# A change to a kernel

A Trainium2 kernel in Tile for eight cores. Each change is traced through the code before it is run; then its result is given, and at the end why.

## The inputs

From the reference program:

~~~python
kernel_name = 'mk_early_fusion_d1_tok_img768_r4_cf69c9'
~~~

The reference program's inputs, by name, type and shape, before any split over the cores:

~~~text
x: bfloat16 [128, 3, 224, 224]
txt: bfloat16 [128, 77, 192]
L0_tok_W: bfloat16 [192, 768]
L0_tok_b: bfloat16 [192]
L0_tok_pos: bfloat16 [1, 196, 192]
L0_attn_theta: bfloat16 [96]
L0_attn_W_combine: bfloat16 [192, 96]
L0_ffn_router_w: bfloat16 [192, 4]
L0_ffn_router_b: bfloat16 [4]
L0_ffn_w1: bfloat16 [4, 192, 192]
L0_ffn_b1: bfloat16 [4, 192]
L0_ffn_w2: bfloat16 [4, 192, 192]
L0_ffn_b2: bfloat16 [4, 192]
~~~

## The kernel

This version passes the check below.

~~~python
import math
import numpy as np
from concourse import bass, mybir
from concourse.libnrt import CoreAddress, get_fabric, logical_to_physical_core_id
BF = mybir.dt.bfloat16
F32 = mybir.dt.float32
I32 = mybir.dt.int32
ALU = mybir.AluOpType
ACTF = mybir.ActivationFunctionType
PE = mybir.EngineType.PE
POOL = mybir.EngineType.Pool
SP = mybir.EngineType.SP
ACT = mybir.EngineType.Activation
NI = 16
GI = 4
NG = NI // GI
NT = 2 * GI + 1
S = 274
SP_ = 278
RO, T0, T1 = 0, 18, 146
TOFF = (T0, T1)
HST = 2 * S
STR = 4 * HST + SP_
BW = STR // 5
RND = 12582912.0
TWO_PI = 6.283185
BIG = 1.0e30
PIECES = [(g_, tuple(range(GI)), 0, NT) for g_ in range(NG - 1)] + [(NG - 1, (0, 1, 2), 0, 6), (NG - 1, (3, 4), 6, NT)]
def input_shard_spec():
    b = ("core_a", "core_b", "hbm")
    return {"x": (b, None, None, None), "txt": (b, None, None)}
def _route(arm):
    tgt = arm.logical - arm.logical % 8
    phys = logical_to_physical_core_id(tgt % 128, arm.node_id_4)
    dst = CoreAddress.from_physical(phys)
    mask = get_fabric().get_dma_mask(arm.pa.rid, int(arm.pa.se_id), dst.rid, int(dst.se_id))
    return dst.pnc, dst.rid, mask
def _arm_of(arm, r):
    base = arm.logical - arm.logical % 8
    return [a for a in (type(arm)(k, n=128) for k in range(128)) if a.logical == base + r][0]
def kernel(tc, ins, outs):
    nc = tc.nc
    out = outs[0]
    x, txt = ins["x"], ins["txt"]
    v, s, g, t = nc.vector, nc.scalar, nc.gpsimd, nc.tensor
    from contextlib import ExitStack
    es = ExitStack()
    with es:
        P = lambda name, bufs, **k: es.enter_context(tc.tile_pool(name=name, bufs=bufs, **k))
        cp = P("const", 1)
        xp = P("xp", 4)
        hp = P("hp", 2)
        vp = P("vp", 2)
        wk = P("wk", 2)
        ep = P("ep", 2)
        fp = P("fp", 1)
        dp = P("dram", 1, space=bass.MemoryType.DRAM)
        pss = P("pss", 2, space=bass.MemoryType.PSUM)
        psm = P("psm", 2, space=bass.MemoryType.PSUM)
        def mtile(shape, dt=F32):
            return psm.tile(shape, dt, name="m", tag="m")
        def stile():
            return pss.tile([128, 3, 512], F32, name="sc", tag="sc")
        rv = [dp.tile([7, len(im), 273, 192], BF, name=f"rv{c}") for c, (gi, im, k0, k1) in enumerate(PIECES)]
        wnat = cp.tile([128, 2, 768], BF, name="wnat")
        W = ins["L0_tok_W"]
        nc.sync.dma_start(out=wnat[:, 0, :], in_=W[0:128, :])
        nc.sync.dma_start(out=wnat[0:64, 1, :], in_=W[128:192, :])
        def inline(name, arr):
            tb = nc.inline_tensor(np.ascontiguousarray(arr.astype(np.float32)))
            tl = cp.tile(list(arr.shape), BF, name=name)
            g.dma_start(out=tl[:], in_=tb[:])
            return tl
        ident = inline("ident", np.eye(128))
        sel = np.zeros((128, GI, 128))
        for b in range(GI):
            for j in range(4):
                for i in range(17):
                    sel[32 * b + i, b, 32 * j + i] = 1
        sel = inline("sel", sel)
        bd = np.zeros((128, 3, 4, 9))
        for j in range(4):
            bd[32 * j:32 * j + 32, :, j, :] = 1
        bd = inline("bd", bd.reshape(128, 108))
        mk = np.zeros((96, 4))
        for p in range(96):
            mk[p, (p // 8) % 4] = 1
        mkr = inline("mkr", np.repeat(mk, 32, axis=1).reshape(96, 4, 32))
        mkt = nc.inline_tensor(np.ascontiguousarray(mk.astype(np.float32)))
        mask4 = cp.tile([96, 4], F32, name="mask4")
        halfpi = cp.tile([128, 1], F32, name="halfpi")
        v.memset(halfpi[:], math.pi / 2)
        xts, hG = {}, {}
        def load_txt(gi, q=nc.sync):
            hg = hp.tile([128, NT, 192], BF, name="hg", bufs=3)
            g.memset(hg[:, 8, :], 0.0)
            for b in range(GI):
                q.dma_start(out=hg[32 * b:32 * b + 17, 8, :], in_=txt[gi * GI + b, 60:77, :])
            for b in range(GI):
                q = nc.sync
                q.dma_start(out=hg[98:128, 2 * b:2 * b + 2, :], in_=txt[gi * GI + b, 0:60, :].rearrange("(p j) d -> p j d", j=2))
            hG[gi] = hg
        def load_img(im):
            xt = xp.tile([96, 3137], BF, name="xt")
            src = x[im].rearrange("c (h p) w -> c p h w", p=16)
            for c in range(3):
                nc.sync.dma_start(out=xt[16 * c:16 * c + 16, 1:3137].rearrange("p (h w) -> p h w", h=14), in_=src[c])
            for c in range(3):
                nc.sync.dma_start(out=xt[48 + 16 * c:64 + 16 * c, 0:3136].rearrange("p (h w) -> p h w", h=14), in_=src[c])
            xts[im] = xt
        warm = cp.tile([128, 512], BF, name="warm")
        v.memset(warm[:], 0.0)
        wps = mtile([128, 512])
        def keep_warm(n):
            for _ in range(n):
                t.matmul(wps[:], warm[:, 0:128], warm[:], start=True, stop=True)
        load_img(0)
        posb = cp.tile([98, 2, 192], F32, name="posb")
        pos_t = cp.tile([98, 2, 192], BF, name="pos_t")
        nc.scalar.dma_start(out=pos_t[:], in_=ins["L0_tok_pos"][0].rearrange("(p j) d -> p j d", j=2))
        b_t = cp.tile([98, 192], BF, name="b_t")
        nc.scalar.dma_start(out=b_t[:], in_=ins["L0_tok_b"][None, :].broadcast_to([98, 192]))
        th = cp.tile([128, 96], BF, name="th")
        nc.scalar.dma_start(out=th[:], in_=ins["L0_attn_theta"][None, :].broadcast_to([128, 96]))
        load_txt(0, nc.scalar)
        nc.sync.dma_start(out=mask4[:], in_=mkt[:])
        for im in range(1, GI):
            load_img(im)
        wcn = cp.tile([128, 2, 96], BF, name="wcn")
        nc.sync.dma_start(out=wcn[:, 0, :], in_=ins["L0_attn_W_combine"][0:128, :])
        nc.sync.dma_start(out=wcn[0:64, 1, :], in_=ins["L0_attn_W_combine"][128:192, :])
        keep_warm(10)
        wp = cp.tile([128, 2, 8, 2, 48], BF, name="wp")
        for k, n in ((0, 128), (1, 64)):
            for par in range(2):
                v.tensor_copy(wp[0:n, k, :, par, :], wnat[0:n, k, :].rearrange("h (q m r) -> h r m q", m=8, r=2)[:, par])
        wt = cp.tile([96, 8, 192], BF, name="wt")
        for mh in range(2):
            for k, n, o in ((0, 128, 0), (1, 64, 128)):
                ps = mtile([96, 4, n], BF)
                for m in range(4):
                    t.transpose(ps[:, m, :], wp[0:n, k, 4 * mh + m, :, :].rearrange("h r q -> h (r q)"), ident[0:n, 0:n])
                v.tensor_copy(wt[:, 4 * mh:4 * mh + 4, o:o + n], ps[:])
        v.tensor_tensor(posb[:], pos_t[:], b_t[:, None, :].broadcast_to([98, 2, 192]), op=ALU.add)
        def reduce_turns(u, f, tmp):
            v.tensor_scalar(tmp, u, 0.25, RND, op0=ALU.add, op1=ALU.add)
            v.scalar_tensor_tensor(f, tmp, RND, u, op0=ALU.subtract, op1=ALU.subtract, reverse1=True)
        ct = cp.tile([128, 96], BF, name="ct")
        thu = cp.tile([128, 96], F32, name="thu")
        thw = cp.tile([128, 96], F32, name="thw")
        thf = cp.tile([128, 96], F32, name="thf")
        rwa = cp.tile([128, 4], BF, name="rwa")
        rwb = cp.tile([128, 4], BF, name="rwb")
        rb = cp.tile([128, 4], BF, name="rb")
        w1a = cp.tile([128, 4, 192], BF, name="w1a")
        w1b = cp.tile([128, 4, 192], BF, name="w1b")
        w2c = cp.tile([128, 6, 192], BF, name="w2c")
        b2a = cp.tile([128, 192], BF, name="b2a")
        wcT = cp.tile([96, 192], BF, name="wcT")
        atRs = [cp.tile([128, 96], BF, name=f"atR{i}") for i in range(2)]
        dpads = [cp.tile([128, NT, 128], BF, name=f"dpad{i}") for i in range(2)]
        zps = [cp.tile([128, NT, 256], BF, name=f"zp{i}") for i in range(2)]
        def load_consts():
            w1 = ins["L0_ffn_w1"]
            g.memset(rwb[64:128], 0.0)
            g.memset(w1b[64:128], 0.0)
            g.memset(w1b[64:68], -BIG)
            g.memset(b2a[:], 0.0)
            for i in range(2):
                g.memset(atRs[i][:], 0.0)
                g.memset(dpads[i][:], 0.0)
                g.memset(zps[i][:, :, 192:256], 0.0)
            nc.sync.dma_start(out=rwa[:], in_=ins["L0_ffn_router_w"][0:128, :])
            nc.sync.dma_start(out=rwb[0:64], in_=ins["L0_ffn_router_w"][128:192, :])
            nc.sync.dma_start(out=rb[:], in_=ins["L0_ffn_router_b"][None, :].broadcast_to([128, 4]))
            nc.sync.dma_start(out=w1a[:], in_=w1[:, 0:128, :].rearrange("e k h -> k e h"))
            nc.sync.dma_start(out=w1b[0:64], in_=w1[:, 128:192, :].rearrange("e k h -> k e h"))
            for e in range(4):
                nc.sync.dma_start(out=w1b[64 + e:65 + e, e, :], in_=ins["L0_ffn_b1"][e:e + 1, :])
            nc.sync.dma_start(out=w2c[:], in_=ins["L0_ffn_w2"].rearrange("e h d -> (e h) d").rearrange("(c k) d -> k c d", k=128))
            nc.sync.dma_start(out=b2a[64:68, :], in_=ins["L0_ffn_b2"][:, :])
        def wc_prep():
            ps = mtile([96, 192], BF)
            t.transpose(ps[:, 0:128], wcn[:, 0, :], ident[:])
            t.transpose(ps[:, 128:192], wcn[0:64, 1, :], ident[0:64, 0:64])
            v.tensor_copy(wcT[:], ps[:])
        def bn(st, src, k):
            v.bn_stats(st[:, k, :], src[:, k, :])
        def ln_stats(st, a0, a1):
            n = a1 - a0
            mvt = wk.tile([128, 6, NT], F32, name="mv", tag="mv", bufs=3)
            mean, var, y, a, d, rs = (mvt[:, i, 0:n] for i in range(6))
            st = st[:, a0:a1]
            me, mo = st[:, :, 1], st[:, :, 4]
            v.tensor_tensor(d, me, mo, op=ALU.subtract)
            v.tensor_tensor(var, st[:, :, 2], st[:, :, 5], op=ALU.add)
            v.scalar_tensor_tensor(d, d, 0.25, d, op0=ALU.mult, op1=ALU.mult)
            v.tensor_scalar(var, var, 1.0 / 192, 1e-5, op0=ALU.mult, op1=ALU.add)
            v.tensor_tensor(var, var, d, op=ALU.add)
            v.tensor_tensor(mean, me, mo, op=ALU.add)
            v.tensor_single_scalar(y.bitcast(I32), var.bitcast(I32), 1, op=ALU.logical_shift_right)
            v.tensor_scalar_mul(mean, mean, 0.5)
            v.tensor_scalar(y.bitcast(I32), y.bitcast(I32), -1.0, float(0x5F3759DF), op0=ALU.mult, op1=ALU.add)
            for _ in range(2):
                v.scalar_tensor_tensor(a, y, -0.5, y, op0=ALU.mult, op1=ALU.mult)
                v.tensor_tensor(a, a, var, op=ALU.mult)
                v.scalar_tensor_tensor(y, a, 1.5, y, op0=ALU.add, op1=ALU.mult)
            return mean, y, rs
        VG, ST = {}, {}
        def start_group(gi):
            va = vp.tile([128, NT, 12, 9], BF, name="va")
            g.memset(va[:, :, :, 8:9], 1.0)
            qq = vp.tile([128, NT, 128], BF, name="qq")
            g.memset(qq[:, :, 96:128], 0.0)
            qT = vp.tile([96, GI, SP_], BF, name="qT")
            g.memset(qT[:, :, S:SP_], 0.0)
            qM = vp.tile([96, GI, 4, SP_], BF, name="qM")
            qR = vp.tile([96, GI, 128], BF, name="qR")
            vb = vp.tile([128, GI, 108], BF, name="vb")
            VG[gi] = (va, qq, qT, qM, qR, vb)
        def st_of(gi):
            if gi not in ST:
                ST[gi] = wk.tile([128, NT, 6], F32, name="sta", tag="sta", bufs=3)
                bn(ST[gi], hG[gi], 8)
            return ST[gi]
        XR = {}
        def xcopy(im):
            if im >= NI:
                return
            xr = xp.tile([96, 1600], BF, name="xr", bufs=3)
            g.memset(xr[:, 1568:1600], 0.0)
            g.tensor_copy(xr[:, 0:1568].rearrange("q (m j p) -> q m j p", m=8, j=2), xts[im][:, 1:3137].rearrange("q (p j m r) -> q r m j p", j=2, m=8, r=2)[:, 0])
            XR[im] = xr
        def embed_halves(im):
            gi, b = im // GI, im % GI
            def half(j):
                def f():
                    ps, xr, hg = mtile([128, 192]), XR[im], hG[gi]
                    for m in range(8):
                        c0 = 196 * m + 98 * j
                        t.matmul(ps[:], xr[:, c0:c0 + 128], wt[:, m, :], start=(m == 0), stop=(m == 7))
                    v.tensor_tensor(hg[0:98, 2 * b + j, :], ps[0:98], posb[:, j, :], op=ALU.add)
                    bn(st_of(gi), hg, 2 * b + j)
                    if j == 1:
                        xcopy(im + 2)
                return f
            return [half(0), half(1)]
        def embed(im):
            for h in embed_halves(im):
                h()
        def ln_cos_a(gi, a0, a1):
            hg = hG[gi]
            mean, y, rs = ln_stats(st_of(gi), a0, a1)
            n = a1 - a0
            v.tensor_scalar_mul(rs, y, 1.0 / (2 * math.pi))
            u = wk.tile([128, NT, 96], F32, name="u", bufs=1)
            w = wk.tile([128, NT, 96], F32, name="w", bufs=1)
            for k in range(n):
                v.tensor_scalar(u[:, k, :], hg[:, a0 + k, 0:96], mean[:, k:k + 1], rs[:, k:k + 1], op0=ALU.subtract, op1=ALU.mult)
            f = wk.tile([128, NT, 96], F32, name="f", bufs=1)
            reduce_turns(u[:, 0:n], f[:, 0:n], w[:, 0:n])
            return f
        def ln_cos_b(gi, a0, a1, f):
            n = a1 - a0
            va, qq = VG[gi][:2]
            c = wk.tile([128, NT, 96], BF, name="c", bufs=1)
            s.activation(c[:, 0:n], f[:, 0:n], ACTF.Sin, bias=halfpi[:], scale=TWO_PI)
            v.tensor_tensor(qq[:, a0:a1, 0:96], c[:, 0:n], ct[:, None, :].broadcast_to([128, n, 96]), op=ALU.mult)
            g.tensor_copy(va[:, a0:a1, :, 0:8], qq[:, a0:a1, 0:96].rearrange("p n (h d) -> p n h d", d=8))
        def prep_vb(gi):
            va, vb = VG[gi][0], VG[gi][5]
            ps = mtile([128, GI, 108])
            for b in range(GI):
                t.matmul(ps[:, b, :], sel[:, b, :], va[:, 8, :, :].rearrange("p h d -> p (h d)"), start=True, stop=True, skip_group_check=True)
            v.tensor_tensor(vb[:], ps[:], bd[:, None, :].broadcast_to([128, GI, 108]), op=ALU.mult)
        def prep(gi, b0, n, eng):
            va, qq, qT, qM, qR, vb = VG[gi]
            ps = mtile([128, n, SP_], BF)
            for i in range(n):
                b = b0 + i
                for k, o, w_, idn in ((8, RO, 18, ident[:, 32 * b:32 * b + 18]), (2 * b, T0, 128, ident[:]), (2 * b + 1, T1, 128, ident[:])):
                    t.transpose(ps[:, i, o:o + w_], qq[:, k, :], idn)
            v.tensor_copy(qT[:, b0:b0 + n, 0:S], ps[0:96, :, 0:S])
            eng.tensor_tensor(qR[:, b0:b0 + n].rearrange("p n (j k) -> p n j k", j=4), qT[:, b0:b0 + n, None, 0:32].broadcast_to([96, n, 4, 32]), mkr[:, None].broadcast_to([96, n, 4, 32]), op=ALU.mult)
            for j in range(4):
                v.tensor_scalar_mul(qM[:, b0:b0 + n, j, :], qT[:, b0:b0 + n], mask4[:, j:j + 1])
        def scores(im, k, E):
            gi, b = im // GI, im % GI
            va, qq, qT, qM, qR, vb = VG[gi]
            sc = stile()
            lo, hi = BW * k, BW * (k + 1)
            segs = []
            for j in range(4):
                for tt in range(2):
                    a0 = HST * j + S * tt
                    segs.append((a0, a0 + S, j, tt))
            segs.append((4 * HST, STR, None, None))
            for a0, a1, j, tt in segs:
                a, e = max(lo, a0), min(hi, a1)
                if a >= e:
                    continue
                for gr in range(3):
                    rows = slice(32 * gr, 32 * gr + 32)
                    if j is None:
                        w_ = qR[rows, b, :]
                    else:
                        w_ = qM[rows, b, j, TOFF[tt]:TOFF[tt] + 128]
                    t.matmul(sc[:, gr, a - lo:e - lo], w_, qT[rows, b, a - a0:e - a0], start=True, stop=True, skip_group_check=True)
            s.activation(E[:, :, lo:hi], sc[:, :, 0:BW], ACTF.Exp, scale=1.0 / math.sqrt(8.0))
        def tail_thunks(im, E, h2, atR, st2):
            gi, b = im // GI, im % GI
            box = {}
            def pv(si):
                def f():
                    va, vb = VG[gi][0], VG[gi][5]
                    so = (T0, T1, RO)[si]
                    ps = mtile([128, 108])
                    for gr in range(3):
                        t.matmul(ps[:, 36 * gr:36 * gr + 36], E[:, gr, 4 * HST + so:4 * HST + so + 128], vb[:, b, 36 * gr:36 * gr + 36], start=(gr == 0), stop=False, skip_group_check=True)
                        for j in range(4):
                            hd = 4 * gr + j
                            for tt in range(2):
                                o = HST * j + S * tt + so
                                t.matmul(ps[:, 9 * hd:9 * hd + 9], E[:, gr, o:o + 128], va[:, 2 * b + tt, hd, :], start=False, stop=(gr == 2 and j == 3 and tt == 1), skip_group_check=True)
                    n = 128 if si < 2 else 17
                    pvh = ps[0:n].rearrange("p (h d) -> p h d", d=9)
                    rc = wk.tile([128, 12], F32, name="rc", bufs=4)
                    v.reciprocal(rc[0:n], pvh[:, :, 8])
                    if si == 0:
                        box["at"] = wk.tile([128, 2, 96], BF, name="at")
                    dst = box["at"][:, si, :] if si < 2 else atR[32 * b:32 * b + 17]
                    v.tensor_tensor(dst.rearrange("p (h d) -> p h d", d=8), pvh[:, :, 0:8], rc[0:n, :, None].broadcast_to([n, 12, 8]), op=ALU.mult)
                return f
            def c():
                ps = mtile([96, 2, 128], BF)
                for j in range(2):
                    t.transpose(ps[:, j, :], box["at"][:, j, :], ident[:])
                aT = wk.tile([96, 2, 128], BF, name="aT")
                v.tensor_copy(aT[:], ps[:])
                box["aT"] = aT
            def d():
                ps = mtile([128, 2, 192])
                for j in range(2):
                    t.matmul(ps[:, j, :], box["aT"][:, j, :], wcT[:], start=True, stop=True, skip_group_check=True)
                v.tensor_tensor(h2[:, 2 * b:2 * b + 2, :], ps[:], hG[gi][:, 2 * b:2 * b + 2, :], op=ALU.add)
                bn(st2, h2, 2 * b)
                bn(st2, h2, 2 * b + 1)
            return [pv(0), pv(1), c, pv(2), d]
        def attn_rem(gi, h2, atR, st2):
            ps = mtile([96, 128], BF)
            t.transpose(ps[:], atR[:], ident[:])
            aT = wk.tile([96, 128], BF, name="aTr")
            v.tensor_copy(aT[:], ps[:])
            ps = mtile([128, 192])
            t.matmul(ps[:], aT[:], wcT[:], start=True, stop=True)
            v.tensor_tensor(h2[:, 8, :], ps[:], hG[gi][:, 8, :], op=ALU.add)
            bn(st2, h2, 8)
        def ffn_thunks(pi, h2, st2):
            gi, ims, a0, a1 = PIECES[pi]
            n = a1 - a0
            z = zps[pi % 2]
            dpad = dpads[pi % 2]
            box = {}
            pre, mid, post = [], [], []
            def p0():
                mean, y, rs = ln_stats(st2, a0, a1)
                for k in range(n):
                    v.tensor_scalar(z[:, k, 0:192], h2[:, a0 + k, :], mean[:, k:k + 1], y[:, k:k + 1], op0=ALU.subtract, op1=ALU.mult)
                hz = fp.tile([128, NT, 192], BF, name="hz", bufs=2)
                g.tensor_tensor(hz[:, 0:n], h2[:, a0:a1], z[:, 0:n, 0:192], op=ALU.add)
                box["hz"] = hz
                box["za"] = fp.tile([128, NT, 128], BF, name="za", bufs=2)
                box["zb"] = fp.tile([128, NT, 128], BF, name="zb", bufs=2)
            pre.append(p0)
            def ptr(k0, m, which):
                def f():
                    ps = mtile([128, 8, 128], BF)
                    for k in range(m):
                        t.transpose(ps[:, k, :], z[:, k0 + k, 128 * which:128 * which + 128], ident[:])
                    dst = box["zb"] if which else box["za"]
                    v.tensor_copy(dst[:, k0:k0 + m, :], ps[:, 0:m, :])
                return f
            for which in range(2):
                for k0 in range(0, n, 5):
                    pre.append(ptr(k0, min(5, n - k0), which))
            def router():
                za, zb = box["za"], box["zb"]
                lp = mtile([128, NT, 4])
                for k in range(n):
                    t.matmul(lp[:, k, :], za[:, k, :], rwa[:], start=True, stop=False, skip_group_check=True)
                    t.matmul(lp[:, k, :], zb[:, k, :], rwb[:], start=False, stop=True, skip_group_check=True)
                lgt = fp.tile([128, NT, 4], F32, name="lg")
                lg = lgt[:, 0:n]
                v.tensor_tensor(lg, lp[:, 0:n], rb[:, None, :].broadcast_to([128, n, 4]), op=ALU.add)
                mx = fp.tile([128, NT], F32, name="mx")
                v.tensor_reduce(mx[:, 0:n], lg, axis=mybir.AxisListType.X, op=ALU.max)
                get = fp.tile([128, NT, 4], F32, name="ge")
                ge = get[:, 0:n]
                v.tensor_tensor(ge, lg, mx[:, 0:n, None].broadcast_to([128, n, 4]), op=ALU.is_ge)
                v.tensor_copy(dpad[:, 0:n, 64:65], ge[:, :, 0:1])
                for e in range(1, 4):
                    v.tensor_tensor(dpad[:, 0:n, 64 + e:65 + e], ge[:, :, e - 1:e], ge[:, :, e:e + 1], op=ALU.is_lt)
                    if e < 3:
                        v.tensor_tensor(ge[:, :, e:e + 1], ge[:, :, e - 1:e], ge[:, :, e:e + 1], op=ALU.max)
            pre.append(router)
            def onehot(k0, m):
                def f():
                    ps = mtile([128, 8, 128], BF)
                    for k in range(m):
                        t.transpose(ps[:, k, :], dpad[:, k0 + k, :], ident[:])
                    v.tensor_copy(box["zb"][64:68, k0:k0 + m, :], ps[64:68, 0:m, :])
                return f
            for k0 in range(0, n, 5):
                pre.append(onehot(k0, min(5, n - k0)))
            w1af = w1a[:].rearrange("p e h -> p (e h)")
            w1bf = w1b[:].rearrange("p e h -> p (e h)")
            def f1(c):
                def f():
                    if c == 0:
                        box["gT"] = fp.tile([128, 6, NT * 128], BF, name="gT")
                    zaf = box["za"][:].rearrange("p n k -> p (n k)")
                    zbf = box["zb"][:].rearrange("p n k -> p (n k)")
                    sc = stile()
                    scf = sc[:].rearrange("p a b -> p (a b)")
                    N = 128 * n
                    for zf, wf, st_ in ((zaf, w1af, True), (zbf, w1bf, False)):
                        for o in range(0, N, 512):
                            e = min(o + 512, N)
                            t.matmul(scf[:, o:e], wf[:, 128 * c:128 * c + 128], zf[:, o:e], start=st_, stop=not st_, skip_group_check=True)
                    s.activation(box["gT"][:, c, 0:N], scf[:, 0:N], ACTF.Gelu)
                return f
            for c in range(6):
                mid.append(f1(c))
            def f2(k0, m):
                def f():
                    if k0 == 0:
                        box["og"] = fp.tile([128, NT, 192], BF, name="og", bufs=2)
                    gT, og = box["gT"], box["og"]
                    ps = mtile([128, 2, 192])
                    for k in range(m):
                        for c in range(6):
                            t.matmul(ps[:, k, :], gT[:, c, 128 * (k0 + k):128 * (k0 + k) + 128], w2c[:, c, :], start=(c == 0), stop=False, skip_group_check=True)
                        t.matmul(ps[:, k, :], box["zb"][:, k0 + k, :], b2a[:], start=False, stop=True, skip_group_check=True)
                    v.tensor_tensor(og[:, k0:k0 + m, :], ps[:, 0:m, :], box["hz"][:, k0:k0 + m, :], op=ALU.add)
                return f
            for k0 in range(0, n, 2):
                post.append(f2(k0, min(2, n - k0)))
            post.append(lambda: send(pi, box["og"]))
            return pre, mid, post
        es.enter_context(tc.manual_schedule(engines={mybir.EngineType.Activation, PE}))
        cc = es.enter_context(tc.collective(replica_groups=[list(range(8))], shared_outs=[r[:] for r in rv], sems=len(PIECES)))
        state = {"entry": True}
        def send(pi, og):
            gi, ims, a0, a1 = PIECES[pi]
            ni = len(ims)
            nmain = a1 - a0 - (1 if a1 == NT else 0)
            rem = a1 == NT
            for arm in tc.SwitchCoreId([POOL], n=128):
                r = arm.logical % 8
                if r == 0:
                    if pi == 0:
                        cc.wait_entry_barrier(synchronizes=[rv[0][:]])
                    parts = [(out, GI * gi)]
                    kw = None
                    put = lambda d, s_: g.dma_start(out=d, in_=s_)
                    base = lambda b: out[GI * gi + b]
                else:
                    pid, rid, mask = _route(arm)
                    kw = dict(remote_sem=cc.sems[pi], pid=pid, routing_id=rid, dma_engine_mask=mask)
                    put = lambda d, s_: cc.remote_dma(d, s_, **kw)
                b0 = a0 // 2
                nb = nmain // 2
                if r == 0:
                    dm = out[GI * gi + b0:GI * gi + b0 + nb, 0:256, :]
                else:
                    dm = rv[pi][r - 1][0:nb, 0:256, :]
                put(dm.rearrange("b (p j) d -> p b j d", j=2), og[:, 0:nmain, :].rearrange("p (b j) d -> p b j d", j=2))
                if rem:
                    for b in range(GI):
                        if r == 0:
                            dr = out[GI * gi + b, 256:273, :]
                        elif nb == GI:
                            dr = rv[pi][r - 1][b, 256:273, :]
                        else:
                            dr = rv[pi][r - 1][nb, 17 * b:17 * b + 17, :]
                        put(dr, og[32 * b:32 * b + 17, nmain, :])
        def recv(pi):
            gi, ims, a0, a1 = PIECES[pi]
            rem = a1 == NT
            nb = (a1 - a0) // 2
            for arm in tc.SwitchCoreId([POOL], n=128):
                if arm.logical % 8 != 0:
                    continue
                tot = 0
                for q in range(1, 8):
                    tot += bin(_route(_arm_of(arm, q))[2]).count("1")
                cc.wait_inc(cc.sems[pi], tot * (1 + (GI if rem else 0)), acquire=[rv[pi][:]])
                for q in range(7):
                    i0 = (q + 1) * NI + GI * gi
                    if nb == GI:
                        g.dma_start(out=out[i0:i0 + GI].rearrange("b (p j) d -> (b p) (j d)", p=91), in_=rv[pi][q].rearrange("b (p j) d -> (b p) (j d)", p=91))
                        continue
                    g.dma_start(out=out[i0 + a0 // 2:i0 + a0 // 2 + nb, 0:256, :], in_=rv[pi][q][0:nb, 0:256, :])
                    if rem:
                        g.dma_start(out=out[i0:i0 + GI, 256:273, :], in_=rv[pi][q][nb, 0:17 * GI, :].rearrange("(b r) d -> b r d", b=GI))
        xcopy(0)
        xcopy(1)
        start_group(0)
        v.tensor_scalar_mul(thu[:], th[:], 1.0 / (2 * math.pi))
        reduce_turns(thu[:], thf[:], thw[:])
        s.activation(ct[:], thf[:], ACTF.Sin, bias=halfpi[:], scale=TWO_PI)
        f = ln_cos_a(0, 8, 9)
        ln_cos_b(0, 8, 9, f)
        keep_warm(6)
        embed(0)
        f = ln_cos_a(0, 0, 2)
        ln_cos_b(0, 0, 2, f)
        keep_warm(6)
        embed(1)
        prep_vb(0)
        keep_warm(6)
        prep(0, 0, 1, v)
        load_consts()
        wc_prep()
        fbox = {}
        def weave(a, b):
            r, n, m = [], len(a), len(b)
            ia = ib = 0
            while ia < n or ib < m:
                if ib >= m or (ia < n and ia * m <= ib * n):
                    r.append(a[ia])
                    ia += 1
                else:
                    r.append(b[ib])
                    ib += 1
            return r
        def spread(units, bg, lead=1):
            n = len(units)
            for u in units[:lead]:
                u()
            rest = units[lead:]
            m = len(rest) + 1
            for i in range(m):
                for th_ in bg[len(bg) * i // m:len(bg) * (i + 1) // m]:
                    th_()
                if i < len(rest):
                    rest[i]()
        def lna(gi):
            def f():
                start_group(gi)
                fbox[gi] = ln_cos_a(gi, 0, NT)
            return f
        loads = {0: (range(4, 11), (1, 2)), 1: (range(11, 15), (3,)), 2: (range(15, 16), ()), 3: ((), ())}
        behind = {(0, 0): (2, 3), (0, 1): (4, 5), (0, 2): (6, 7), (0, 3): (8,)}
        for q in range(1, 3):
            behind.update({(q, 0): (4 * q + 5,), (q, 1): (4 * q + 6, 4 * q + 7), (q, 2): (4 * q + 8,) if q == 1 else (), (q, 3): ()})
        prev_tail = []
        pend_ffn = None
        post_late = []
        recv_at = None
        for gi in range(NG):
            h2 = hp.tile([128, NT, 192], BF, name="h2")
            st2 = wk.tile([128, NT, 6], F32, name="stb", tag="stb")
            atR = atRs[gi % 2]
            last = gi == NG - 1
            ims, txs = loads[gi]
            for q in txs[:1] if gi == 0 else ():
                load_txt(q)
            for im in ims:
                load_img(im)
            for q in txs[1:] if gi == 0 else txs:
                load_txt(q)
            fpre = fmid = fpost = []
            if pend_ffn is not None:
                fpre, fmid, fpost = pend_ffn
            if last:
                preA, midA, postA = ffn_thunks(NG - 1, h2, st2)
                preB, midB, postB = ffn_thunks(NG, h2, st2)
            for b in range(GI):
                im = gi * GI + b
                E = ep.tile([128, 3, STR], BF, name="E")
                units = [lambda k=k, E=E, im=im: scores(im, k, E) for k in range(5)]
                emb = []
                for q in behind.get((gi, b), ()):
                    emb += embed_halves(q)
                bg, late = emb, []
                if b == 0:
                    if gi == 0:
                        bg = [lambda: fbox.__setitem__("b", ln_cos_a(0, 2, 4))] + emb
                    else:
                        bg = weave(emb, post_late)
                        late = fpre[:1]
                if b == 1:
                    if gi == 0:
                        bg = [lambda: fbox.__setitem__("c", ln_cos_a(0, 4, 8))] + emb
                    else:
                        bg = weave(fpre[1:3], emb)
                if b == 2:
                    bg = weave(fpre[3:], emb)
                    if gi == 0:
                        late = [lna(gi + 1)]
                    elif not last:
                        bg = [lna(gi + 1)] + bg
                if b == 3:
                    if not last:
                        bg = (fpost[:2] or emb) + [lambda gi=gi: prep_vb(gi + 1), lambda gi=gi: prep(gi + 1, 0, 2, g)] + fpost[2:3] + [lambda gi=gi: prep(gi + 1, 2, 2, g)]
                        post_late = fpost[3:]
                    else:
                        bg, late = fpost, preA
                spread(units, weave(prev_tail, bg) + late)
                if gi > 1 and b == 1:
                    recv(gi - 2)
                if last and b == 3:
                    recv(gi - 1)
                prev_tail = tail_thunks(im, E, h2, atR, st2)
                if b == 3:
                    prev_tail.append(lambda gi=gi, h2=h2, atR=atR, st2=st2: attn_rem(gi, h2, atR, st2))
                if gi == 0 and b == 0:
                    ln_cos_b(0, 2, 4, fbox["b"])
                    prep(0, 1, 1, v)
                if gi == 0 and b == 1:
                    ln_cos_b(0, 4, 8, fbox["c"])
                    prep(0, 2, 2, v)
                if b == 2:
                    if fmid:
                        for u in weave(fmid, prev_tail):
                            u()
                        prev_tail = []
                    if not last:
                        ln_cos_b(gi + 1, 0, NT, fbox[gi + 1])
            if not last:
                pend_ffn = ffn_thunks(gi, h2, st2)
            else:
                for th_ in weave(prev_tail, midA) + weave(preB, postA) + midB + postB:
                    th_()
        for pi in range(NG - 1, len(PIECES)):
            recv(pi)
~~~

## The check

Each version is built for the chip and then run in the instruction-level simulator with its race detector on. The run must end, and the outputs must be finite and agree with the reference within bounds. A version can fail by a data race, a semaphore race, a deadlock, NaN or inf, wrong values, a read of memory that it has not written, or a refusal by the build. The simulator fills memory that was never written with NaN and refuses most reads of bytes that still belong to an earlier tile. Tile gives a tile its slot at its first write; tiles of one tag take their slots in the order in which the code first writes them, while other ready work may be reordered; a deadlock over slots is found when the kernel is built.

## Change 1, to the kernel above

~~~diff
--- before.py
+++ after.py
@@ -62,10 +62,9 @@
         def stile():
             return pss.tile([128, 3, 512], F32, name="sc", tag="sc")
         rv = [dp.tile([7, len(im), 273, 192], BF, name=f"rv{c}") for c, (gi, im, k0, k1) in enumerate(PIECES)]
-        wnat = cp.tile([128, 2, 768], BF, name="wnat")
+        wnat = cp.tile([96, 2, 768], BF, name="wnat")
         W = ins["L0_tok_W"]
-        nc.sync.dma_start(out=wnat[:, 0, :], in_=W[0:128, :])
-        nc.sync.dma_start(out=wnat[0:64, 1, :], in_=W[128:192, :])
+        nc.sync.dma_start(out=wnat[:], in_=W.rearrange("(k p) d -> p k d", k=2))
         def inline(name, arr):
             tb = nc.inline_tensor(np.ascontiguousarray(arr.astype(np.float32)))
             tl = cp.tile(list(arr.shape), BF, name=name)
@@ -96,9 +95,7 @@
             g.memset(hg[:, 8, :], 0.0)
             for b in range(GI):
                 q.dma_start(out=hg[32 * b:32 * b + 17, 8, :], in_=txt[gi * GI + b, 60:77, :])
-            for b in range(GI):
-                q = nc.sync
-                q.dma_start(out=hg[98:128, 2 * b:2 * b + 2, :], in_=txt[gi * GI + b, 0:60, :].rearrange("(p j) d -> p j d", j=2))
+            q.dma_start(out=hg[98:128, 0:2 * GI, :].rearrange("p (b j) d -> p b (j d)", j=2), in_=txt[gi * GI:gi * GI + GI, 0:60, :].rearrange("b (p j) d -> p b (j d)", j=2))
             hG[gi] = hg
         def load_img(im):
             xt = xp.tile([96, 3137], BF, name="xt")
@@ -114,29 +111,28 @@
         def keep_warm(n):
             for _ in range(n):
                 t.matmul(wps[:], warm[:, 0:128], warm[:], start=True, stop=True)
-        load_img(0)
         posb = cp.tile([98, 2, 192], F32, name="posb")
         pos_t = cp.tile([98, 2, 192], BF, name="pos_t")
-        nc.scalar.dma_start(out=pos_t[:], in_=ins["L0_tok_pos"][0].rearrange("(p j) d -> p j d", j=2))
         b_t = cp.tile([98, 192], BF, name="b_t")
-        nc.scalar.dma_start(out=b_t[:], in_=ins["L0_tok_b"][None, :].broadcast_to([98, 192]))
         th = cp.tile([128, 96], BF, name="th")
-        nc.scalar.dma_start(out=th[:], in_=ins["L0_attn_theta"][None, :].broadcast_to([128, 96]))
-        load_txt(0, nc.scalar)
+        wcn = cp.tile([96, 2, 96], BF, name="wcn")
+        load_img(0)
+        nc.sync.dma_start(out=th[:], in_=ins["L0_attn_theta"][None, :].broadcast_to([128, 96]))
+        load_txt(0)
+        nc.sync.dma_start(out=pos_t[:], in_=ins["L0_tok_pos"][0].rearrange("(p j) d -> p j d", j=2))
+        nc.sync.dma_start(out=b_t[:], in_=ins["L0_tok_b"][None, :].broadcast_to([98, 192]))
         nc.sync.dma_start(out=mask4[:], in_=mkt[:])
-        for im in range(1, GI):
+        nc.sync.dma_start(out=wcn[:], in_=ins["L0_attn_W_combine"].rearrange("(k p) d -> p k d", k=2))
+        for im in range(1, GI + 2):
             load_img(im)
-        wcn = cp.tile([128, 2, 96], BF, name="wcn")
-        nc.sync.dma_start(out=wcn[:, 0, :], in_=ins["L0_attn_W_combine"][0:128, :])
-        nc.sync.dma_start(out=wcn[0:64, 1, :], in_=ins["L0_attn_W_combine"][128:192, :])
         keep_warm(10)
-        wp = cp.tile([128, 2, 8, 2, 48], BF, name="wp")
-        for k, n in ((0, 128), (1, 64)):
+        wp = cp.tile([96, 2, 8, 2, 48], BF, name="wp")
+        for k, n in ((0, 96), (1, 96)):
             for par in range(2):
                 v.tensor_copy(wp[0:n, k, :, par, :], wnat[0:n, k, :].rearrange("h (q m r) -> h r m q", m=8, r=2)[:, par])
         wt = cp.tile([96, 8, 192], BF, name="wt")
         for mh in range(2):
-            for k, n, o in ((0, 128, 0), (1, 64, 128)):
+            for k, n, o in ((0, 96, 0), (1, 96, 96)):
                 ps = mtile([96, 4, n], BF)
                 for m in range(4):
                     t.transpose(ps[:, m, :], wp[0:n, k, 4 * mh + m, :, :].rearrange("h r q -> h (r q)"), ident[0:n, 0:n])
@@ -181,8 +177,8 @@
             nc.sync.dma_start(out=b2a[64:68, :], in_=ins["L0_ffn_b2"][:, :])
         def wc_prep():
             ps = mtile([96, 192], BF)
-            t.transpose(ps[:, 0:128], wcn[:, 0, :], ident[:])
-            t.transpose(ps[:, 128:192], wcn[0:64, 1, :], ident[0:64, 0:64])
+            for k in range(2):
+                t.transpose(ps[:, 96 * k:96 * k + 96], wcn[:, k, :], ident[0:96, 0:96])
             v.tensor_copy(wcT[:], ps[:])
         def bn(st, src, k):
             v.bn_stats(st[:, k, :], src[:, k, :])
@@ -224,12 +220,12 @@
                 bn(ST[gi], hG[gi], 8)
             return ST[gi]
         XR = {}
-        def xcopy(im):
+        def xcopy(im, eng=g):
             if im >= NI:
                 return
-            xr = xp.tile([96, 1600], BF, name="xr", bufs=3)
+            xr = xp.tile([96, 1600], BF, name="xr", bufs=4)
             g.memset(xr[:, 1568:1600], 0.0)
-            g.tensor_copy(xr[:, 0:1568].rearrange("q (m j p) -> q m j p", m=8, j=2), xts[im][:, 1:3137].rearrange("q (p j m r) -> q r m j p", j=2, m=8, r=2)[:, 0])
+            eng.tensor_copy(xr[:, 0:1568].rearrange("q (m j p) -> q m j p", m=8, j=2), xts[im][:, 1:3137].rearrange("q (p j m r) -> q r m j p", j=2, m=8, r=2)[:, 0])
             XR[im] = xr
         def embed_halves(im):
             gi, b = im // GI, im % GI
@@ -242,7 +238,7 @@
                     v.tensor_tensor(hg[0:98, 2 * b + j, :], ps[0:98], posb[:, j, :], op=ALU.add)
                     bn(st_of(gi), hg, 2 * b + j)
                     if j == 1:
-                        xcopy(im + 2)
+                        xcopy(im + 3)
                 return f
             return [half(0), half(1)]
         def embed(im):
@@ -366,9 +362,6 @@
                 mean, y, rs = ln_stats(st2, a0, a1)
                 for k in range(n):
                     v.tensor_scalar(z[:, k, 0:192], h2[:, a0 + k, :], mean[:, k:k + 1], y[:, k:k + 1], op0=ALU.subtract, op1=ALU.mult)
-                hz = fp.tile([128, NT, 192], BF, name="hz", bufs=2)
-                g.tensor_tensor(hz[:, 0:n], h2[:, a0:a1], z[:, 0:n, 0:192], op=ALU.add)
-                box["hz"] = hz
                 box["za"] = fp.tile([128, NT, 128], BF, name="za", bufs=2)
                 box["zb"] = fp.tile([128, NT, 128], BF, name="zb", bufs=2)
             pre.append(p0)
@@ -403,6 +396,10 @@
                     if e < 3:
                         v.tensor_tensor(ge[:, :, e:e + 1], ge[:, :, e - 1:e], ge[:, :, e:e + 1], op=ALU.max)
             pre.append(router)
+            def hzf():
+                hz = fp.tile([128, NT, 192], BF, name="hz", bufs=2)
+                g.tensor_tensor(hz[:, 0:n], h2[:, a0:a1], z[:, 0:n, 0:192], op=ALU.add)
+                box["hz"] = hz
             def onehot(k0, m):
                 def f():
                     ps = mtile([128, 8, 128], BF)
@@ -412,6 +409,7 @@
                 return f
             for k0 in range(0, n, 5):
                 pre.append(onehot(k0, min(5, n - k0)))
+            pre.append(hzf)
             w1af = w1a[:].rearrange("p e h -> p (e h)")
             w1bf = w1b[:].rearrange("p e h -> p (e h)")
             def f1(c):
@@ -503,24 +501,24 @@
                     g.dma_start(out=out[i0 + a0 // 2:i0 + a0 // 2 + nb, 0:256, :], in_=rv[pi][q][0:nb, 0:256, :])
                     if rem:
                         g.dma_start(out=out[i0:i0 + GI, 256:273, :], in_=rv[pi][q][nb, 0:17 * GI, :].rearrange("(b r) d -> b r d", b=GI))
-        xcopy(0)
+        xcopy(0, v)
         xcopy(1)
+        xcopy(2)
         start_group(0)
+        keep_warm(4)
+        embed(0)
         v.tensor_scalar_mul(thu[:], th[:], 1.0 / (2 * math.pi))
         reduce_turns(thu[:], thf[:], thw[:])
         s.activation(ct[:], thf[:], ACTF.Sin, bias=halfpi[:], scale=TWO_PI)
         f = ln_cos_a(0, 8, 9)
         ln_cos_b(0, 8, 9, f)
-        keep_warm(6)
-        embed(0)
         f = ln_cos_a(0, 0, 2)
         ln_cos_b(0, 0, 2, f)
-        keep_warm(6)
+        keep_warm(8)
         embed(1)
         prep_vb(0)
-        keep_warm(6)
+        keep_warm(2)
         prep(0, 0, 1, v)
-        load_consts()
         wc_prep()
         fbox = {}
         def weave(a, b):
@@ -550,7 +548,7 @@
                 start_group(gi)
                 fbox[gi] = ln_cos_a(gi, 0, NT)
             return f
-        loads = {0: (range(4, 11), (1, 2)), 1: (range(11, 15), (3,)), 2: (range(15, 16), ()), 3: ((), ())}
+        loads = {0: (range(6, 12), (1, 2)), 1: (range(12, 16), (3,)), 2: ((), ()), 3: ((), ())}
         behind = {(0, 0): (2, 3), (0, 1): (4, 5), (0, 2): (6, 7), (0, 3): (8,)}
         for q in range(1, 3):
             behind.update({(q, 0): (4 * q + 5,), (q, 1): (4 * q + 6, 4 * q + 7), (q, 2): (4 * q + 8,) if q == 1 else (), (q, 3): ()})
@@ -592,11 +590,11 @@
                         late = fpre[:1]
                 if b == 1:
                     if gi == 0:
-                        bg = [lambda: fbox.__setitem__("c", ln_cos_a(0, 4, 8))] + emb
+                        bg = [lambda: fbox.__setitem__("c", ln_cos_a(0, 4, 8)), load_consts] + emb
                     else:
-                        bg = weave(fpre[1:3], emb)
+                        bg, late = emb, fpre[1:3]
                 if b == 2:
-                    bg = weave(fpre[3:], emb)
+                    bg = fpre[3:5] + emb[:1] + fpre[5:6] + emb[1:] + fpre[6:]
                     if gi == 0:
                         late = [lna(gi + 1)]
                     elif not last:
@@ -631,7 +629,7 @@
             if not last:
                 pend_ffn = ffn_thunks(gi, h2, st2)
             else:
-                for th_ in weave(prev_tail, midA) + weave(preB, postA) + midB + postB:
+                for th_ in weave(prev_tail, midA) + weave(preB, postA[:2]) + midB + postA[2:] + postB:
                     th_()
         for pi in range(NG - 1, len(PIECES)):
             recv(pi)
~~~

### Trace

1. Diff inventory, in order.
 - `wnat` becomes [96,2,768], loaded by one DMA.
 - `load_txt`: four DMAs into `hg[98:128]` become one.
 - The loads move to the sync queue in a new order; `wcn` becomes [96,2,96]; images 0..5 load up front (tag `xt`, 4 slots).
 - `wp`/`wt` are cut 96+96, and `wc_prep` likewise.
 - `xcopy` takes an engine; `xr` has 4 slots and runs three images ahead.
 - `hz` moves from `p0` to a new last thunk `hzf`.
 - `embed(0)` runs before the cosine of tile 8; `keep_warm` counts change.
 - `load_consts` moves to group 0, b==1; `loads` is re-ranged; the slices of `fpre` change.
 - The last line puts `midB` between `postA[:2]` and `postA[2:]` (tags `gT`, `sc`, `m`).

2. Weights. `W.rearrange("(k p) d -> p k d", k=2)` puts row 96k+p at partition p. The transposes use `ident[0:96, 0:96]`, and `ps` is [96,4,96] bf16, 768 bytes, inside one bank. `wt` columns 0:96 and 96:192 receive k=0 and k=1, so all 192 are written. `wcn` follows the same pattern into `wcT[96,192]`. Row order is preserved.

3. Text DMA. The destination is p, b, (j d), with j stepping 192 elements; tile 2b+j at partition 98+p receives text row 2p+j. The old loop wrote the same. The leading dim stays the partition, as the Trainium skill's SBUF page demands.

4. Does running ahead read an image before its load? `xcopy(im + 3)` in `embed(1)` reads `xts[4]`, already loaded. In (0,0), `embed(3)` needs `xts[6]`, from `range(6, 12)` emitted at the top of group 0. In (0,3), `embed(8)` needs 11, the last of that range. In (1,0), `embed(9)` needs 12, from `range(12, 16)`. `embed(12)` needs 15, and `embed(13)` returns at NI. Images im..im+3 occupy four `xr` slots. The load of image 11 waits for `xcopy(7)`, which follows `embed(4)` and needs nothing queued behind that load. All are defined in time.

5. Does the late `load_consts` overwrite live data? It memsets `atRs[0]`, which `pv(2)` of image 0 also writes, both during (0,1). `weave(prev_tail, bg)` has 5 and 6 entries: pv0, ln_cos_a, load_consts, pv1, half, c, half, pv2. The memset is traced before pv2, and Tile orders the overlapping writes. `zps`, `dpads` and the ffn weights are first used in group 1. That closes.

6. Space for the extra `xr` slot (+3200 bytes), per partition with 32-byte padding: const 37120, xp 25216+12800=38016, hp 17280, vp 34560, wk 16448, ep 29696, fp 37248. The sum is 210368. The usable amount per the Trainium skill's SBUF page is about 208 KiB, leaving about 2,400 bytes. It fits. PSUM is unchanged: 2×3 banks of `sc` plus 2 of `m`, eight in all. `wps` holds one `m` slot until the last `keep_warm(2)`; each other `m` tile of that time is evacuated by VectorE before the next needs the remaining slot.

7. `fpre` slices, n=9: p0, four ptr, router, two onehot, hzf, nine entries. Group b==0 runs [:1], b==1 runs [1:3], b==2 runs [3:5], [5:6] and [6:]. Every entry runs once and in order. `box["hz"]` is set before any `f2`, and `z` is not rewritten until two pieces later. `xcopy(0, v)` is a bf16 copy from SBUF to SBUF, legal on VectorE.

8. Last line: `weave(preB, postA[:2]) + midB + postA[2:] + postB`. For piece A, a0=0 and a1=6, so n=6. `range(0, n, 2)` gives f2(0), f2(2), f2(4), then send. Thus `postA[:2]` is f2(0) and f2(2), and f2(4) is traced after all six entries of `midB`. Question: does `midB` touch anything f2(4) still needs?

9. `box["gT"] = fp.tile([128, 6, NT * 128], BF, name="gT")` has no `bufs`, and `fp = P("fp", 1)`, so `gT` has one slot. Piece A's `gT` is read by f2(4): `gT[:, c, 128 * (k0 + k):...]` with k0=4, k=0,1. Its slot is free only after those matmuls. Piece B's `gT` gets the slot at its first write, the Gelu of `f1(0)` in `midB`. In the earlier order all of `postA` preceded `midB`, so the slot was released first.

10. Could TensorE do f2(4) first? `tc.manual_schedule(engines={mybir.EngineType.Activation, PE})` covers both engines concerned, so their instructions stay in the written order. On TensorE the order is f1 of B for c=0..5, then f2(4).
 - f1(0) takes one `sc` slot and its matmuls finish; its Gelu on ScalarE waits for the `gT` slot.
 - f1(1) takes the second `sc` slot.
 - f1(2) needs a third. `pss` has 2, and the first is freed only when Gelu(0) has read it.
 - Gelu(0) waits for f2(4), and f2(4) stands behind f1(2) on TensorE.

 The cycle is f1(2) → Gelu(0) → f2(4) → f1(2). Even without the `sc` limit, ScalarE and TensorE would only escape if all six f1 could run without a Gelu, which would need six slots.

11. Other tags in that tail: `og` and `hz` have two slots. With piece 2 sent already, A and B each find one, so they add no second cycle. `za` and `zb` likewise.

12. Weighing: the weights, text, run-ahead, constants and space closed on printed lines. The single-slot `gT` with f2(4) written after `midB` is a circular wait on every schedule that keeps the manual order of TensorE and ScalarE. Slot deadlocks are found when the kernel is built, so this should be met before any run. The forecast is a deadlock.

Verdict before the run: it deadlocks (chance of passing: 4 in 100).

### Result

The version deadlocked.

~~~text
concourse.bass_interp.DeadlockException: Deadlock detected!
Tile gT_6923 (needed by I-6927, InstActivation from kernel.py::428) is waiting for a slot of tag 'gT' (without tag= or offset=, a tile's tag is its name) of pool 'fp' (bufs=1); all of that tag's slots are held by gT_6715.
Tile sc_6932 (needed by I-6933, InstMatmult from kernel.py::427) is waiting for a slot of tag 'sc' (without tag= or offset=, a tile's tag is its name) of pool 'pss' (bufs=2); all of that tag's slots are held by sc_6924, sc_6928.
If the tiles on a line above must be live at the same time, raise bufs= for their tag or give some of them another tag.
Core 0, ins I-6931, InstActivation from kernel.py::428 deadlocked waiting for instruction I-6927, InstActivation from kernel.py::428 to start in instruction I-6931
Core 0, ins I-6934, InstMatmult from kernel.py::427 deadlocked waiting for instruction I-6933, InstMatmult from kernel.py::427 to start in instruction I-6934
Core 0, ins I-6935, InstActivation from kernel.py::428 deadlocked waiting for instruction I-6934, InstMatmult from kernel.py::427 to complete in instruction I-6935
Core 0, ins I-6935, InstActivation from kernel.py::428 deadlocked waiting for instruction I-6931, InstActivation from kernel.py::428 to start in instruction I-6935
Core 0, ins I-6937, InstMatmult from kernel.py::427 deadlocked waiting for instruction I-6933, InstMatmult from kernel.py::427 to start in instruction I-6937
Core 0, ins I-6939, InstActivation from kernel.py::428 deadlocked waiting for instruction I-6938, InstMatmult from kernel.py::427 to complete in instruction I-6939
Core 0, ins I-6939, InstActivation from kernel.py::428 deadlocked waiting for instruction I-6933, InstMa
~~~

## Trying a fix

Steps 9 and 10 found it: gT_6715 is piece A's tile, gT_6923 piece B's, wanted by Gelu I-6927; sc_6924 and sc_6928 hold both slots that sc_6932 (I-6933) needs. The third f2 of A must precede midB; a second gT would cost 13824 bytes.

~~~diff
--- before.py
+++ after.py
@@ -630,5 +630,5 @@
                 pend_ffn = ffn_thunks(gi, h2, st2)
             else:
-                for th_ in weave(prev_tail, midA) + weave(preB, postA[:2]) + midB + postA[2:] + postB:
+                for th_ in weave(prev_tail, midA) + weave(preB, postA[:3]) + midB + postA[3:] + postB:
                     th_()
         for pi in range(NG - 1, len(PIECES)):
~~~

Piece A has three f2 thunks, so postA[:3] ends every read of its gT before the first Gelu of midB; only the send stays behind midB. The send needs og alone, and og has two slots, one free since piece 2 was sent. Other uses of gT keep f2 before the next fmid. The risk is a second fault, such as a race or wrong values, in the parts that the build stop kept from running; the trace found none. Chance of passing: 86 in 100.

The patched version passed the check.

The run confirms that the ring is gone, and step 6's space sum fits unchanged; the patched version was not run on a chip. The patch cures the fault and gives up that line's delay of the third `f2`; the send stays behind `midB`. "The third f2 of A must precede midB" is false: on TensorE it need only precede the third `f1` of `midB`.

## Why change 1 failed

With one slot to a tag, a new tile waits for the last read of the old one, and that read must not itself wait for the new tile's blocked write, directly or through the slots of another tag. The slot count comes from `P("fp", 1)`, the written order from `tc.manual_schedule`. In the passing kernel `weave(preB, postA)` stood ahead of `midB`, so every read of piece A's `gT` came first.

On a chip. The build stops while the instructions are being ordered, so no program exists and nothing reaches a chip.

The trace in hindsight. Steps 8 to 10 decided it. Step 6's sum of 210368 recounts exactly, and the patched version, which allocates the same tiles, bears out that it fits. Step 5's weave order (five against six entries) and step 7's nine `fpre` entries recount too. The pass of the patched version, which keeps the weights, text load, run-ahead, late constants and `hzf` of this change, settles steps 2 to 5, 7 and 11 for the check.

To carry over. When a consumer is moved behind the producer that needs its tile's slot, on engines held to written order, follow what that producer's blocked writes hold, here the `sc` slots. If the consumer's engine must first pass an instruction that needs one of those held slots, because no other slot of that tag is free, the wait is circular.
